# A change to a kernel

A Trainium2 kernel in raw Bass. Each change is traced through the code before it is run; then its result is given, and at the end why.

## The inputs

From the reference program:

~~~python
kernel_name = 'mk_flamingo_gated_d2_seqx_r8_696e46'
~~~

The reference program's inputs, by name, type and shape:

~~~text
x: float32 [4, 256, 256]
ctx_1024: float32 [4, 256, 128]
g_xattn: float32 [2]
g_ffn: float32 [2]
L0_xattn_Wq: float32 [128, 128]
L0_xattn_bq: float32 [128]
L0_xattn_Wk: float32 [128, 128]
L0_xattn_bk: float32 [128]
L0_ffn_w_gate_up: float32 [2048, 256]
L0_ffn_w_proj: float32 [256, 1024]
L1_xattn_in_proj_w: float32 [256, 128]
L1_xattn_conv_w: float32 [256, 4]
L1_xattn_conv_b: float32 [256]
L1_xattn_x_proj_w: float32 [40, 256]
L1_xattn_dt_proj_w: float32 [256, 8]
L1_xattn_dt_proj_b: float32 [256]
L1_xattn_A_log: float32 [256, 16]
L1_xattn_D: float32 [256]
L1_ffn_router_weight: float32 [256, 64]
L1_ffn_gate_proj: float32 [64, 256, 96]
L1_ffn_up_proj: float32 [64, 256, 96]
L1_ffn_down_proj: float32 [64, 96, 256]
~~~

## The kernel

This version passes the check below. Parts that the changes do not touch are left out, as marked.

~~~python
from contextlib import ExitStack
import numpy as np
import concourse.bass as bass
from concourse import mybir
ALU = mybir.AluOpType
ACT = mybir.ActivationFunctionType
AX = mybir.AxisListType
F32 = mybir.dt.float32
BF16 = mybir.dt.bfloat16
F16 = mybir.dt.float16
I16 = mybir.dt.int16
I32 = mybir.dt.int32
P = 128
B, L, D, C = 4, 256, 256, 128
TOK = B * L
NT = TOK // P
H = 1024
HC = H // P
GROUP = 64
DI, DS, DR, DC = 256, 16, 8, 4
XD = DR + 2 * DS
E, I, TOPK, CAP = 64, 96, 8, 128
HI, LO = 16, 8
assert CAP == P == HI * LO
GE = 8
GROUPS = ((0, 2), (2, E // GE))
FIRST = GROUPS[0][1] * GE
AT_ONCE = 1
RING = 16
PRE = 16
NX = 8
ROUNDS = E // NX
TAKEN = -3.0e38
LN_EPS = 1e-5
RMS_EPS = float(np.finfo(np.float32).eps)
NACC = 2
ON_PE = (1, 4, 7)
AROWS = TOK + P
XW = D + E
XR = 48
B_ROW = 32
PHASES = 4
STEPS = PHASES * DS
UNITS = STEPS // 4
ON_DVE = tuple(f for f in range(UNITS) if f % 4)
PAIRS = STEPS // 2
def part(ap, *dims, offset=0):
    return bass.AP(tensor=ap.tensor, offset=ap.offset + offset, ap=[list(ap.ap[0])] + [list(d) for d in dims])
def silus_before(f):
    return sum(1 if g in ON_DVE else 2 for g in range(f))
class Semaphores:
    def __init__(self, sem):
# ... lines 53 to 69 left out
        self.prod_ok = sem("prod_ok")
        self.sum_ok = sem("sum_ok")
        self.y_sb = sem("y_sb")
# ... lines 73 to 87 left out
        self.attT_ps = sem("attT_ps")
        self.att_r = sem("att_r")
        self.sp_c = sem("sp_c")
        self.sp_ln = sem("sp_ln")
        self.sp_relu = sem("sp_relu")
        self.u_sb = sem("u_sb")
        self.du_sb = sem("du_sb")
        self.xm_ps = sem("xm_ps")
        self.acc_ok = sem("acc_ok")
        self.xs_rest = sem("xs_rest")
        self.xs_lo = sem("xs_lo")
        self.scan_ok = sem("scan_ok")
        self.pair_ok = sem("pair_ok")
        self.last_ok = sem("last_ok")
        self.hsq_ok = sem("hsq_ok")
        self.ss_sb = sem("ss_sb")
        self.rms_ok = sem("rms_ok")
        self.r_mask = sem("r_mask")
        self.r_topsum = sem("r_topsum")
        self.m_idx = sem("m_idx")
        self.m_ye = sem("m_ye")
        self.idx_ok = sem("idx_ok")
        self.ld_ssmw = sem("ld_ssmw")
        self.xin_ps = sem("xin_ps")
        self.xin_sb = sem("xin_sb")
# ... lines 113 to 142 left out
        self.xn4T_ps = sem("xn4T_ps")
        self.xn4T_sb = sem("xn4T_sb")
# ... lines 145 to 155 left out
        self.y2_sb = sem("y2_sb")
# ... lines 157 to 178 left out
def build(nc, x, ctx_in, g_xattn, g_ffn, Wq, bq, Wk, bk, w_gate_up, w_proj, in_proj_w, conv_w, conv_b,
          x_proj_w, dt_proj_w, dt_proj_b, A_log, D_skip, router_w, gate_proj, up_proj, down_proj, out):
    with ExitStack() as stack:
        def sb(name, shape, dt=F32):
            return stack.enter_context(nc.sbuf_tensor(name, shape, dt))
        def sem(name):
            return stack.enter_context(nc.semaphore(name))
        bank = [stack.enter_context(nc.psum_tensor(f"bank{i}", [P, 512], F32)) for i in range(8)]
        bc_rows = nc.dram_tensor("bc_rows", [2 * DS, TOK], F32, kind="Internal").ap()
        routed = nc.dram_tensor("routed", [TOK, XW], F32, kind="Internal").ap()
        sums = nc.dram_tensor("sums", [NACC * AROWS, D], F32, kind="Internal").ap()
        x_res = sb("x_res", [P, NT, D])
        xw = sb("xw", [P, NT, XW])
        xnT = sb("xnT", [P, 2, TOK])
# ... lines 193 to 201 left out
        tg = sb("tg", [P, 4])
# ... lines 203 to 205 left out
        skip_diag = part(xin[:, 0, 0, 0:1], (P, 2), (1, P), offset=TOK)
# ... lines 207 to 219 left out
        prod = scan_buf[:, 7:11]
        C_buf = part(bc_buf[:, 2, 0:1], (512, 4), (1, 512))
        y_buf = bc_buf[:, 0:2]
# ... lines 223 to 232 left out
        ARENA = RING * (2 * 2 * I + D)
# ... lines 234 to 237 left out
        NQ = 16 * D + 2 * H
# ... lines 239 to 246 left out
        NG = NQ // GROUP
# ... lines 248 to 262 left out
        ident = sb("ident", [P, P])
# ... lines 264 to 282 left out
        def grid(base, k, dt=F32):
            v = part(base, (1, NT * E), offset=k * NT * E)
            return (v if dt is F32 else v.bitcast(dt)).rearrange("p (j e) -> p j e", e=E)
# ... lines 286 to 312 left out
        ye_parts = part(ssm_flat, (1, 9 * D // 2), offset=6656).bitcast(BF16).rearrange("p (b c d) -> p b c d", b=3, d=D)
        ye_rest = part(ssm_flat, (1, D), offset=7808)
        def of_input():
            return bank[0][:, 0:D]
        def of_gate():
            return bank[1][:, 0:I]
        def of_up():
            return bank[1][:, I:2 * I]
        def of_hidden():
            return bank[2][0:I, 0:P]
        def of_result():
            return bank[3][:, 0:D]
        def x3_of(j):
            return bank[(5, 4, 0, 3)[j // 2]][:, (j % 2) * D:(j % 2) * D + D]
        tiles = "p a (b d) -> p (a b) d"
        acc_rows = [v.rearrange(tiles, d=D) for v in (delta[:, :, :], du[:, :, :], u[:, :, :], Bbc)]
        res = xnT[:, :, :].rearrange(tiles, d=D)
        def over_group(part2):
            g = q_groups[part2]
            return part(q_scale[:, g.start:g.start + 1], (1, g.stop - g.start), (0, GROUP))
        s = Semaphores(sem)
        ld_C = [sem(f"ld_C{k}") for k in range(2)]
        ld_B = [sem(f"ld_B{k}") for k in range(2)]
        ld_moe = [sem(f"ld_moe{k}") for k in range(2)]
        m_gather = [sem(f"m_gather{k}") for k in range(NX)]
# ... lines 338 to 340 left out
        halves = range(2)
        xn = [xw[:, j, 0:D] for j in range(NT)]
        def of_step(k):
            phase, n = k // DS, k % DS
            th, h = phase // 2, phase % 2
            return th, h, n, slice(th * 512, th * 512 + 512)
        @block.sync
        def _(sp):
# ... lines 349 to 361 left out
            sp.wait_ge(s.xd_sb, 2)
            sp.dma_start(bc_rows[0:DS], xdbl[DR:DR + DS, :]).then_inc(s.st_bc, 16)
            sp.dma_start(bc_rows[DS:2 * DS], xdbl[B_ROW:B_ROW + DS, :]).then_inc(s.st_bc, 16)
            sp.wait_ge(s.st_bc, 32)
            sp.wait_ge(s.en_ps, NT)
            def rows(q, first):
                th, h, n, t = of_step(2 * q)
                src = bc_rows[first + n:first + n + 1, :]
                return bass.AP(tensor=src.tensor, offset=src.offset + th * 512, ap=[[0, P], [TOK, 2], [1, 512]])
            def b_load(q):
                if q >= 2:
                    sp.wait_ge(ld_B[q % 2], 16 * (q // 2))
                if q >= 3:
                    sp.wait_ge(s.dBu_ok, 2 * q - 4)
                sp.dma_start(B_buf[q % 3], rows(q, DS)).then_inc(ld_B[q % 2], 16)
            def c_load(q):
                if q >= 2:
                    sp.wait_ge(s.prod_ok, q - 1)
                sp.dma_start(C_buf[:, 2 * (q % 2):2 * (q % 2) + 2, :], rows(q, 0)).then_inc(ld_C[q % 2], 16)
            def moe_load(b, e):
                slot = e % RING
                for k, w in enumerate((gate_proj, up_proj)):
                    sp.dma_start(w_gu[:, k, bass.ds(slot, 2), :],
                                 w[bass.ds(e, 2)].rearrange("e (p t) i -> p e (t i)", t=2)).then_inc(ld_moe[b], 16)
                sp.dma_start(w_dn[:, bass.ds(slot, 2), :],
                             down_proj[bass.ds(e, 2)].rearrange("e i d -> i e d")).then_inc(ld_moe[b], 16)
# ... lines 388 to 422 left out
            def sum_load(a, t, done):
                src = sums[a * AROWS:a * AROWS + TOK, :].rearrange("(p j) d -> p j d", j=NT)
                sp.dma_start(acc_rows[a][:, t], src[:, t]).then_inc(done, 16)
            others = [k for k in range(NX) if k not in ON_PE]
            for a in range(NACC):
                for n, k in enumerate(others):
                    last = (ROUNDS - 1 + n) % 2 == a
                    sp.wait_ge(m_scatter[k], 16 * (ROUNDS if last else ROUNDS - 1))
                for q in range(4):
                    sum_load(a, slice(2 * q, 2 * q + 2), ld_comb[4 * a + q])
# ... lines 433 to 439 left out
        def _(pool):
            pool.memset(ident[:, :], 0.0).then_inc(s.c_fix, 1)
            pool.memset(ones_b[:, :], 1.0).then_inc(s.c_fix, 1)
            pool.memset(ones_f[:, :], 1.0).then_inc(s.c_fix, 1)
# ... lines 444 to 450 left out
            pool.wait_ge(s.c_ident, 1)
            pool.tensor_copy(ident_b[:, :], ident[:, :]).then_inc(s.c_ident, 1)
            pool.affine_select(out=tri[:, :], in_=ones_b[:, :], compare_op=ALU.is_gt, fill=0.0, base=0,
                               pattern=[[1, P]], channel_multiplier=-1).then_inc(s.c_ident, 1)
            pool.memset(zeros_b[:, :], 0.0).then_inc(s.c_ident, 1)
            pool.iota(spare_row[:, :], [[0, 1]], base=TOK + 1, channel_multiplier=1,
                      allow_small_or_imprecise_dtypes=True).then_inc(s.c_ident, 1)
            others = [k for k in range(NX) if k not in ON_PE]
            for k in range(NX):
                first = others.index(k) % 2 if k in others else 0
                step = 0 if k in ON_PE else -AROWS if first else AROWS
                pool.iota(part(sum_base[:, 0:1], (2 * NX, ROUNDS // 2), (NX, 2), offset=k), [[0, ROUNDS // 2], [step, 2]],
                          base=AROWS * first, channel_multiplier=0, allow_small_or_imprecise_dtypes=True).then_inc(s.c_ident, 1)
            pool.iota(val[:, :, :], [[1, HI], [0, FIRST]], base=0, channel_multiplier=0,
                      allow_small_or_imprecise_dtypes=True).then_inc(s.c_ident, 1)
            pool.iota(row_of[:, :, :], [[1, NT], [0, E]], base=1, channel_multiplier=NT,
                      allow_small_or_imprecise_dtypes=True).then_inc(s.c_ident, 1)
            pool.memset(zero_f[:, :], 0.0).then_inc(s.c_pad, 1)
            def ln_rstd(n, chunks=(0, 1)):
                for c in chunks:
                    t = slice(4 * c, 4 * c + 4)
                    pool.wait_ge(s.ln_stats, 16 * n - 8 + 8 * c)
                    pool.tensor_single_scalar(rstd[:, t], mv[:, t, 1], LN_EPS, op=ALU.add).then_inc(s.ln_v, 1)
                    pool.wait_ge(s.ln_v, 2 * n + c - 1)
                    pool.tensor_tensor(rstd[:, t], rstd[:, t], mhalf[:, t], ALU.pow).then_inc(s.ln_r, 1)
# ... lines 476 to 484 left out
            pool.tensor_tensor(du[:, 0, 512:], delta[:, 0, 512:], u[:, 0, 512:], ALU.mult).then_inc(s.du_sb, 1)
            def rest_low(k):
                kc, c = k % 2, slice((k // 2) * 512, (k // 2) * 512 + 512)
                pool.wait_ge(s.xs_mid, k + 1)
                pool.tensor_tensor(xs[:, 2, kc, c], xnT[:, kc, c], xs[:, 1, kc, c], ALU.subtract).then_inc(s.xs_lo, 1)
            rest_low(0)
            rest_low(1)
            def product(q):
                pool.wait_ge(ld_C[q % 2], 16 * (q // 2 + 1))
                pool.wait_ge(s.scan_ok, 2 * q + 2)
                a, b = 2 * (q % 2), 2 * (q % 2) + 2
                f = q // 2
                if q % 2 == 1 and f > 0:
                    pool.wait_ge(s.sum_ok, 3 * f)
                elif f > 0:
                    pool.wait_ge(s.pair_ok, f)
                    pool.wait_ge(s.sum_ok, 3 * f - 2)
                pool.tensor_tensor(prod[:, a:b, :], hs[:, a:b, :], C_buf[:, a:b, :], ALU.mult).then_inc(s.prod_ok, 1)
            def add_pair(f):
                pool.wait_ge(s.prod_ok, 2 * f + 2)
                pool.tensor_tensor(prod[:, 2, :], prod[:, 2, :], prod[:, 0, :], ALU.add).then_inc(s.pair_ok, 1)
            def pool_hidden(f):
                pool.wait_ge(s.silu_ok, silus_before(f + 1))
                if f > 1:
                    pool.wait_ge(s.hsq_ok, f - 1)
                    pool.wait_ge(s.proj_ok, f - 1)
                pool.tensor_tensor(hT[f % 2], gate_sb, up_sb, ALU.mult).then_inc(s.h_ok, 1)
            def add_square(f):
                pool.wait_ge(s.hsq_ok, f + 1)
                pool.wait_ge(s.acc_ok, f + 2)
                pool.tensor_tensor(acc_sq[:, f // 8, :], acc_sq[:, f // 8, :], hsq[f % 2], ALU.add).then_inc(s.acc_ok, 1)
            def rms(c):
                pool.wait_ge(s.ss_sb, c + 1)
                pool.tensor_tensor(rinv[:, 4 * c:4 * c + 4], ssum[:, 4 * c:4 * c + 4], mhalf[:, 0:4], ALU.pow).then_inc(s.rms_ok, 1)
            for f in range(UNITS - 1):
                product(2 * f)
                if f > 0:
                    add_square(f - 1)
                if f > 0 and f not in ON_DVE:
                    pool_hidden(f)
                if f == 10:
                    rms(0)
                if f in (1, 2):
                    rest_low(f + 1)
                product(2 * f + 1)
                if f == 0:
                    pool_hidden(0)
                add_pair(f)
            add_square(UNITS - 2)
            add_square(UNITS - 1)
            product(PAIRS - 2)
            rms(1)
            ln_rstd(3)
            def weights(c):
                t = slice(4 * c, 4 * c + 4)
                pool.wait_ge(s.r_mask, 2 * c + 2)
                pool.wait_ge(s.r_exp, 4 * c + 4)
                pool.tensor_tensor(xw[:, t, D:XW], prob[:, t, :], mask[:, t, :], ALU.mult).then_inc(s.r_w, 1)
            def share(c):
                t = slice(4 * c, 4 * c + 4)
                pool.wait_ge(s.r_w, 2 * c + 1)
                pool.wait_ge(s.r_topsum, 2 * c + 2)
                pool.tensor_tensor(xw[:, t, D:XW], xw[:, t, D:XW], part(rasum[:, 4 * c:4 * c + 1], (1, 4), (0, E)), ALU.mult).then_inc(s.r_w, 1)
# ... lines 548 to 553 left out
            pool.iota(token, [[1, NT], [NT, P]], base=0, channel_multiplier=0,
                      allow_small_or_imprecise_dtypes=True).then_inc(s.m_oh, 1)
            pool.wait_ge(s.ld_routed, 64)
            def gather(e):
                k = e % NX
                pool.wait_ge(s.m_idx, e + 1)
                pool.indirect_dma_start(out=xe[:, k, :], out_offset=None, in_=routed,
                                        in_offset=bass.IndirectOffsetOnAxis(ap=idx2[:, k, 0:1], axis=0)).then_inc(m_gather[k], 16)
            scattered = [e for e in range(E) if e % NX not in ON_PE]
            def scatter(e):
                k = e % NX
                before = scattered[scattered.index(e) - NACC]
                if scattered.index(e) >= NACC:
                    pool.wait_ge(m_scatter[before % NX], 16 * (before // NX + 1))
                pool.wait_ge(s.m_ye, e + 2)
                pool.indirect_dma_start(out=sums, out_offset=bass.IndirectOffsetOnAxis(ap=idx2[:, k, 1:2], axis=0),
                                        in_=ye[:, k, :], in_offset=None, compute_op=ALU.add).then_inc(m_scatter[k], 16)
            for e in range(NX):
                gather(e)
# ... lines 573 to 583 left out
        def _(act):
# ... lines 585 to 594 left out
            NCOLS = 16 * 4
# ... lines 596 to 602 left out
            for dst, n, src in ((0, DR, 0), (DR, DS, DR + DS)):
                act.activation(xprojT[:, :, dst:dst + n], part(bank[2][:, 0:1], (XD, 2), (1, n), offset=DI + src), ACT.Copy)
            act.activation(xprojT[:, :, B_ROW:B_ROW + DS], part(bank[2][:, 0:1], (XD, 2), (1, DS), offset=DI + DR), ACT.Copy).then_inc(s.wT_sb, 1)
            act.wait_ge(s.wT_ps, 3)
            act.activation(dtT[:, :], bank[3][0:DR, 0:DI], ACT.Copy).then_inc(s.wT_sb, 1)
# ... lines 608 to 626 left out
            def spread(part2):
                act.wait_ge(s.q_scales, 2 * part2 + 2)
                if part2 == 0:
                    act.wait_ge(s.en_ps, 1)
                act.activation(vg[:, q_groups[part2], :], over_group(part2), ACT.Copy).then_inc(s.q_mat, 1)
# ... lines 632 to 646 left out
            def signs(part2):
                act.activation(q_sign[:, q_cols[part2]], q_raw[:, q_cols[part2]], ACT.Sign).then_inc(s.q_cast, 1)
# ... lines 649 to 652 left out
            def normalised_rows(c):
                act.wait_ge(s.nmr_ok, c + 1)
                for j in range(4 * c, 4 * c + 4):
                    act.activation(xn[j], x_res[:, j, :], ACT.Identity, bias=nmr[:, j:j + 1], scale=rstd[:, j:j + 1]).then_inc(s.xn_sb, 1)
# ... lines 657 to 670 left out
            for h in halves:
                act.activation(skip_diag[:, h, :], ident[:, :], ACT.Copy, scale=cols[:, 4 + h:5 + h]).then_inc(s.skip_ok, 1)
            normalised_rows(1)
            def keep_quantised(k):
                act.wait_ge(s.quantT_ps, k + 1)
                src = bank[(5, 6, 7, 0)[k]][:, :].bitcast(BF16).rearrange("p (k a m) -> p k a m", k=2, m=P)
                dst = part(wguT[:, 0, 0:1], (2 * H, 2), (P, 4), (1, P), offset=k * 4 * P)
                act.activation(dst, src, ACT.Copy).then_inc(s.quantT_sb, 1)
            def keep_high(k):
                kc, c = k % 2, slice((k // 2) * 512, (k // 2) * 512 + 512)
                act.wait_ge(s.xn2T_ps, k + 1)
                act.wait_ge(s.q_step, 8)
                act.activation(xs[:, 0, kc, c], bank[1 + k][:, :], ACT.Copy).then_inc(s.xs_hi, 1)
            def keep_middle(k):
                kc, c = k % 2, slice((k // 2) * 512, (k // 2) * 512 + 512)
                act.wait_ge(s.xs_rest, k + 1)
                act.activation(xs[:, 1, kc, c], xnT[:, kc, c], ACT.Copy).then_inc(s.xs_mid, 1)
            def keep_du(p):
                act.wait_ge(s.dBu_ok, DS * p)
                if p == 1:
                    act.wait_ge(s.du_sb, 2)
                act.activation(bank[5][:, :], du[:, p % 2, (p // 2) * 512:(p // 2) * 512 + 512], ACT.Copy).then_inc(s.du_ps, 1)
            def keep_project_weights(k):
                act.wait_ge(s.quantT_ps, 5 + k)
                act.wait_ge(s.st_bc, 32)
                act.activation(wpT[:, :, k * P:k * P + P], bank[1 + k][:, :].bitcast(BF16).rearrange("p (a m) -> p a m", m=P), ACT.Copy).then_inc(s.wpT_sb, 1)
# ... lines 697 to 699 left out
            keep_quantised(1)
            act.wait_ge(s.Aneg, 2)
            act.wait_ge(s.delta_sb, 2)
            act.wait_ge(s.reset_ok, 1)
            def decay(k):
                th, h, n, t = of_step(k)
                if k >= 3:
                    act.wait_ge(s.scan_ok, k - 2)
                act.activation(part(dA[:, k % 3, 0:1], (L, 2), (1, L - 1), offset=1),
                               part(delta[:, h, 0:1], (L, 2), (1, L - 1), offset=th * 512 + 1),
                               ACT.Exp, scale=A_sb[:, h, n:n + 1]).then_inc(s.dA_ok, 1)
            def keep_y(p):
                act.wait_ge(s.sum_ok, 12 * (p + 1) + (1 if p == 3 else 0))
                act.activation(y_buf[:, p % 2, (p // 2) * 512:(p // 2) * 512 + 512], bank[3][:, :], ACT.Copy).then_inc(s.y_sb, 1)
            def keep_projection():
                for k in range(2):
                    act.wait_ge(s.proj_ok, 8)
                    act.activation(xw[:, 2 * k:2 * k + 2, 0:D], bank[1 + k][:, :].rearrange("p (a m) -> p a m", m=D), ACT.Copy).then_inc(s.po_copy, 1)
            def square(f):
                act.wait_ge(s.h_ok, f + 1)
                if f > 1:
                    act.wait_ge(s.acc_ok, f + 1)
                act.activation(hsq[f % 2], hT[f % 2], ACT.Square).then_inc(s.hsq_ok, 1)
            decay(0)
            decay(1)
# ... lines 725 to 755 left out
            def keep_x2(c):
                for kc in range(2):
                    act.wait_ge(s.xn4T_ps, 2 * c + kc + 1)
                    act.activation(x2T[:, kc, c * 512:c * 512 + 512], bank[6 + kc][:, :], ACT.Copy).then_inc(s.xn4T_sb, 1)
            def gate_z(c):
                act.wait_ge(s.nmr_ok, c + 3)
                for j in (4 * c, 4 * c + 2, 4 * c + 1, 4 * c + 3):
                    act.activation(xnT[:, j % 2, (j // 2) * L:(j // 2) * L + L], x_res[:, j, :], ACT.Silu,
                                   bias=nmr[:, j:j + 1], scale=rstd[:, j:j + 1]).then_inc(s.z_sb, 1)
# ... lines 765 to 783 left out
            def take_input(k, e):
                act.wait_ge(s.m_xT_ps, e + 1)
                act.activation(xeT[:, k % 2, :], of_input(), ACT.Copy).then_inc(s.m_xT, 1)
            def act_turned(k):
                act.activation(hhT[0:I, k % 2, :], of_hidden(), ACT.Copy).then_inc(s.m_hT, 1)
            def act_result(k, n):
                act.wait_ge(s.m_y_ps, n)
                act.wait_ge(s.idx_ok, n)
                act.activation(ye[:, k, :], of_result(), ACT.Copy).then_inc(s.m_ye, 1)
# ... lines 793 to 818 left out
        def _(pe):
# ... lines 820 to 844 left out
            ins.then_inc(s.wT_ps, 1)
            def transpose_tokens(n, banks, done, halves=(0, 1)):
                for c in halves:
                    for kc in range(2):
                        for j in range(4):
                            pe.wait_ge(s.xn_sb, NT * (n - 1) + 4 * c + j + 1)
                            ins = pe.transpose(bank[banks[2 * c + kc]][:, j * P:j * P + P], xw[:, 4 * c + j, kc * P:kc * P + P], ident[:, :])
                        ins.then_inc(done, 1)
            pe.wait_ge(s.wT_sb, 4)
            for k in range(4):
                pe.matmul(bank[1 + k][:, :], wqkT[:, k // 2, :], ctxT[:, (k % 2) * 512:(k % 2) * 512 + 512], start=True, stop=True).then_inc(s.qk_ps, 1)
            pe.wait_ge(s.xin_sb, 4)
            transpose_tokens(1, (5, 6, 7, 0), s.xn1T_ps)
            pe.wait_ge(s.qk_sb, 4)
            for j in range(NT):
                b = j // 2
                pe.matmul(bank[1 + b][:, (j % 2) * L:(j % 2) * L + L], qT[:, j * P:j * P + P], kT[:, b * L:b * L + L],
                          start=True, stop=True).then_inc(s.en_ps, 1)
            for c in range(2):
                pe.wait_ge(s.xn1T_sb, c + 1)
# ... lines 865 to 875 left out
            for k in range(4):
                pe.wait_ge(s.xd_sb, k % 2 + 1)
                pe.matmul(bank[(7, 0, 5, 6)[k]][:, :], dtT[:, (k // 2) * P:(k // 2) * P + P], xdbl[0:DR, (k % 2) * 512:(k % 2) * 512 + 512],
                          start=True, stop=True).then_inc(s.dt_ps, 1)
            for j in range(NT):
                b = j // 2
# ... lines 882 to 894 left out
                        ins = pe.transpose(dst[:, kc * 4 + c, :], qv[:, 4 * k + c, kc * P:kc * P + P], ident_b[:, :])
                ins.then_inc(s.quantT_ps, 1)
            pe.wait_ge(s.x1_sb, NT)
            transpose_tokens(2, (1, 2, 3, 4), s.xn2T_ps)
            pe.wait_ge(s.q_step, 10)
            pv = q_r[:, q_cols[1]].rearrange("p (c h) -> p c h", h=H)
            for k in range(2):
                pe.wait_ge(s.xs_rest, k + 1)
                dst = bank[1 + k][:, :].bitcast(BF16).rearrange("p (a m) -> p a m", m=P)
                for c in range(HC):
                    ins = pe.transpose(dst[:, c, :], pv[:, k, c * P:c * P + P], ident_b[:, :])
                ins.then_inc(s.quantT_ps, 1)
            def sum_state(f, a, ready, count, first=False):
                pe.wait_ge(ready, count)
                pe.matmul(bank[3][:, :], ident[:, :], prod[:, a, :], start=first, stop=False, skip_group_check=True).then_inc(s.sum_ok, 1)
            def sum_early(f):
                if f % 4 == 0 and f > 0:
                    pe.wait_ge(s.y_sb, f // 4)
                sum_state(f, 1, s.prod_ok, 2 * f + 1, first=f % 4 == 0)
            def sum_late(f):
                if f < UNITS - 1:
                    sum_state(f, 3, s.prod_ok, 2 * f + 2)
                    sum_state(f, 2, s.pair_ok, f + 1)
                else:
                    sum_state(f, 0, s.prod_ok, 2 * f + 1)
                    sum_state(f, 2, s.last_ok, 1)
                    sum_state(f, 3, s.last_ok, 1)
                if f % 4 == 1:
                    p = f // 4
                    pe.wait_ge(s.skip_ok, 2)
                    t = slice((p // 2) * 512, (p // 2) * 512 + 512)
                    pe.matmul(bank[3][:, :], skip_diag[:, p % 2, :], u[:, p % 2, t], start=False, stop=False, skip_group_check=True)
            def project(f):
                pe.wait_ge(s.h_ok, f + 1)
                for t in range(4):
                    ins = pe.matmul(bank[1 + t // 2][:, (t % 2) * D:(t % 2) * D + D], hT[f % 2][:, t * P:t * P + P], wpT[:, f % 8, :],
                                    start=False, stop=False, skip_group_check=True)
                ins.then_inc(s.proj_ok, 1)
            def zero(banks):
                for k in banks:
                    pe.matmul(bank[k][:, :], zeros_b[:, 0:P], zeros_b[:, :], start=True, stop=False, skip_group_check=True)
            def squares(c, dst):
                pe.wait_ge(s.acc_ok, 8 * c + 10)
                for j in range(4):
                    ins = pe.matmul(dst[:, j:j + 1], acc_sq[:, c, j * P:j * P + P], ones_f[:, 0:1], start=True, stop=True)
                ins.then_inc(s.ss_ps, 1)
# ... lines 941 to 986 left out
            def turn_x2(c):
                pe.wait_ge(s.scan_ok, STEPS)
                pe.wait_ge(s.ss_sb, 2)
                pe.wait_ge(s.xn4T_sb, 2 * c)
                for kc in range(2):
                    for j in range(4 * c, 4 * c + 4):
                        pe.wait_ge(s.x2_sb, j + 1)
                        ins = pe.transpose(bank[6 + kc][:, (j % 4) * P:(j % 4) * P + P], x_res[:, j, kc * P:kc * P + P], ident[:, :])
                    ins.then_inc(s.xn4T_ps, 1)
            def own_part(c):
                pe.wait_ge(s.xn4T_sb, 2 * c + 2)
                for j in range(4 * c, 4 * c + 4):
                    if j == 6:
                        pe.wait_ge(s.y_sb, 4)
                    for kc in range(2):
                        pe.matmul(x3_of(j)[:, kc * P:kc * P + P], x2T[:, kc, j * P:j * P + P], ident[:, :], start=j % 2 == 0 and kc == 0, stop=False,
                                  is_transpose=True, skip_group_check=True)
            def logits_of_x2(c):
                pe.wait_ge(s.x2_sb, 6 + 2 * c)
                pe.wait_ge(s.xn4T_sb, 2 * c + 2)
                for j in range(4 * c, 4 * c + 4):
                    for kc in range(2):
                        pe.matmul(bank[1 + c][:, (j % 4) * E:(j % 4) * E + E], x2T[:, kc, j * P:j * P + P], router_sb[:, kc, :],
                                  start=kc == 0 and j % 4 == 0, stop=False, skip_group_check=True)
            def logits_of_y(c):
                pe.wait_ge(s.y2_sb, 2 * c + 2)
                for j in range(4 * c, 4 * c + 4):
                    for h in halves:
                        ins = pe.matmul(bank[1 + c][:, (j % 4) * E:(j % 4) * E + E], u[:, h, j * P:j * P + P], router_sb[:, h, :],
                                        start=False, stop=h == 1, skip_group_check=True)
                ins.then_inc(s.lg_ps, 1)
            def add_y(c):
                for j in range(4 * c, 4 * c + 4):
                    for h in halves:
                        ins = pe.matmul(x3_of(j)[:, h * P:h * P + P], u[:, h, j * P:j * P + P], ident[:, :], start=False, stop=h == 1, is_transpose=True, skip_group_check=True)
                    ins.then_inc(s.x3_ps, 1)
            def positions(c):
                pe.wait_ge(s.r_mask, 2 * c + 1)
                for j in range(4 * c, 4 * c + 4):
                    for i in range(j + 1):
                        ins = pe.matmul(bank[7][:, j * E:j * E + E], (tri if i == j else ones_b)[:, :], mask_b[:, i, :], start=i == 0, stop=i == j)
                ins.then_inc(s.pos_ps, 1)
            turn_x2(0)
            logits_of_x2(0)
            turn_x2(1)
            own_part(0)
            logits_of_y(0)
            add_y(0)
            logits_of_x2(1)
            logits_of_y(1)
            own_part(1)
            add_y(1)
            pe.wait_ge(s.c_ident, 4)
            positions(0)
            positions(1)
            def tables(a, g0, g1):
                pe.wait_ge(s.oh_ok, 4 + a * (HI + LO + 1))
                for g in range(g0, g1):
                    for j in range(NT):
                        ins = pe.matmul(bank[6 + a][:, g * GE * LO:(g + 1) * GE * LO], oh_hi[:, j, g, :, :], oh_lo[:, :, j, g * GE:(g + 1) * GE],
                                        start=j == 0, stop=j == NT - 1)
                if g1 == GROUPS[a][1]:
                    ins.then_inc(s.tab_ps, 1)
            def by_slot(a):
                pe.wait_ge(s.diag_ok, 6 + 3 * a)
                for g in range(*GROUPS[a]):
                    ins = pe.matmul(bank[6 + a][:, g * GE:(g + 1) * GE], lexp[:, g, :, :], d_eh[:, :], start=True, stop=True)
                ins.then_inc(s.idx_ps, 1)
# ... lines 1055 to 1059 left out
            def turn_input(k, landed):
                pe.wait_ge(m_gather[k], landed)
                for t in range(2):
                    ins = pe.transpose(of_input()[:, t * P:t * P + P], part(xe[:, k, 0:1], (2, P), offset=t), ident[:, :])
                ins.then_inc(s.m_xT_ps, 1)
            def turn_hidden(k, e):
                pe.wait_ge(s.m_hh, e + 2)
                pe.transpose(of_hidden(), hh[:, k % 2, :], ident[:, :]).then_inc(s.m_hT_ps, 1)
            def down(k, slot, e, first=False):
                pe.wait_ge(s.m_hT, e + 2)
                if not first:
                    pe.wait_ge(s.m_ye, e + 1)
                pe.matmul(of_result(), hhT[0:I, k % 2, :], w_dn[:, bass.ds(slot, 1), :], start=True, stop=True).then_inc(s.m_y_ps, 1)
            def place(*parts):
                for which, tiles in parts:
                    for j in tiles:
                        for c in range(3):
                            ins = pe.matmul(bank[4 + j // 2][:, (j % 2) * D:(j % 2) * D + D], places[:, which, j, :], ye_parts[:, which, c, :],
                                            start=False, stop=False, skip_group_check=True)
                ins.then_inc(s.m_placed, 1)
            def place_of_step(k, i):
# ... lines 1081 to 1097 left out
                else:
                    place((2, (5, 6, 7)))
            def pe_experts(i, first=False, last=False):
                for k in range(NX):
                    if k % 2 == 0:
# ... lines 1103 to 1150 left out
        def _(dve):
            def normalise(n, c):
                for j in range(4 * c, 4 * c + 4):
                    dve.wait_ge(s.ln_r, 2 * n - 1 + j // 4)
                    dve.tensor_scalar(xn[j], x_res[:, j, :], mv[:, j, 0:1], rstd[:, j:j + 1], ALU.subtract, ALU.mult).then_inc(s.xn_sb, 1)
            def statistics(n, update=None, updated=None, chunks=(0, 1)):
                for c in chunks:
                    if update:
                        for j in range(4 * c, 4 * c + 4):
                            update(j)
                    for j in range(4 * c, 4 * c + 4):
                        if update:
                            dve.wait_ge(updated, j + 1)
                        dve.bn_stats(stats[:, j, :], x_res[:, j, :]).then_inc(s.ln_stats, 1)
                    for j in range(4 * c, 4 * c + 4):
                        dve.wait_ge(s.ln_stats, 16 * (n - 1) + 4 * c + j + 1)
                        dve.bn_aggr(mv[:, j, :], stats[:, j, :]).then_inc(s.ln_stats, 1)
            def mean_over_deviation(n, c):
                t = slice(4 * c, 4 * c + 4)
                dve.wait_ge(s.ln_r, 2 * n - 1 + c)
                dve.scalar_tensor_tensor(out=nmr[:, t], in0=mv[:, t, 0], scalar=-1.0, in1=rstd[:, t], op0=ALU.mult, op1=ALU.mult).then_inc(s.nmr_ok, 1)
# ... lines 1172 to 1182 left out
            def convolve(h):
                dve.wait_ge(s.xin_sb, 2 * h + 2)
                ub = u[:, h, :].rearrange("p (b l) -> p b l", l=L)
                for k in range(DC):
                    src = xin[:, h, :, k:k + L]
                    if k == 0:
                        dve.tensor_scalar(ub, src, conv_sb[:, h, 0:1], cols[:, h:h + 1], ALU.mult, ALU.add).then_inc(s.conv, 1)
                    else:
                        dve.wait_ge(s.conv, 4 * h + k)
                        dve.scalar_tensor_tensor(out=ub, in0=src, scalar=conv_sb[:, h, k:k + 1], in1=ub, op0=ALU.mult, op1=ALU.add).then_inc(s.conv, 1)
            def scales(part2):
                g = q_groups[part2]
                dve.wait_ge(s.q_cast, part2 + 1)
                dve.tensor_reduce(q_sum[:, g], qg[:, g, :], AX.X, ALU.add).then_inc(s.q_scales, 1)
                dve.wait_ge(s.q_scales, 2 * part2 + 1)
                dve.tensor_scalar(q_scale[:, g], q_sum[:, g], 1.0 / GROUP, 1e-8, ALU.mult, ALU.max).then_inc(s.q_scales, 1)
            def rest_and_mask(part2):
                t = q_cols[part2]
                dve.wait_ge(s.q_mat, part2 + 1)
                dve.tensor_tensor(q_v[:, t], q_v[:, t], q_abs[:, t], ALU.subtract).then_inc(s.q_step, 1)
                dve.wait_ge(s.q_step, 2 * part2 + 1)
                dve.tensor_tensor(q_m[:, t], q_v[:, t], q_abs[:, t], ALU.is_lt).then_inc(s.q_step, 1)
            def restored(part2):
                t = q_cols[part2]
                dve.wait_ge(s.q_step, 2 * part2 + 2)
                dve.tensor_tensor(q_v[:, t], q_v[:, t], q_abs[:, t], ALU.add).then_inc(s.q_step, 1)
            def quantised(part2):
                t = q_cols[part2]
                dve.wait_ge(s.q_cast, part2 + 3)
                dve.wait_ge(s.q_step, 6)
                dve.tensor_tensor(q_sign[:, t], q_sign[:, t], q_m[:, t], ALU.mult).then_inc(s.q_step, 1)
                dve.wait_ge(s.q_step, 2 * part2 + 7)
                dve.tensor_tensor(q_r[:, t], q_v[:, t], q_sign[:, t], ALU.mult).then_inc(s.q_step, 1)
# ... lines 1216 to 1229 left out
            def softplus_rest(h, meanwhile):
                dve.wait_ge(s.sp_exp, h + 1)
                dve.tensor_scalar(Bbc[:, h, :], delta[:, h, :], 1.0, None, ALU.add).then_inc(s.sp_c, 1)
                dve.wait_ge(s.sp_c, 3 * h + 1)
                dve.scalar_tensor_tensor(out=Bbc[:, h, :], in0=Bbc[:, h, :], scalar=-1.0, in1=delta[:, h, :], op0=ALU.add, op1=ALU.subtract).then_inc(s.sp_c, 1)
                dve.wait_ge(s.sp_c, 3 * h + 2)
                dve.wait_ge(s.sp_relu, 2 * h + 2)
                dve.tensor_tensor(Bbc[:, h, :], du[:, h, :], Bbc[:, h, :], ALU.subtract).then_inc(s.sp_c, 1)
                meanwhile()
            dve.wait_ge(s.tg_sb, 1)
            def x1(j):
                dve.wait_ge(s.xm_ps, 2 * (j // 2) + 2)
                dve.scalar_tensor_tensor(out=x_res[:, j, :], in0=bank[1 + j // 2][:, (j % 2) * L:(j % 2) * L + L], scalar=tg[:, 0:1],
                                         in1=x_res[:, j, :], op0=ALU.mult, op1=ALU.add).then_inc(s.x1_sb, 1)
# ... lines 1244 to 1247 left out
            for h in halves:
                dve.wait_ge(s.sp_c, 3 * h + 3)
                dve.wait_ge(s.sp_ln, h + 1)
                dve.tensor_tensor(delta[:, h, :], Cbc[:, h, :], Bbc[:, h, :], ALU.add).then_inc(s.delta_sb, 1)
            quantised(1)
            dve.wait_ge(s.q_step, 10)
            dve.memset(part(dA[:, 0, 0:1], (512, 3), (L, 2), (1, 1)), 0.0).then_inc(s.reset_ok, 1)
            for k in range(4):
                kc, c = k % 2, slice((k // 2) * 512, (k // 2) * 512 + 512)
                dve.wait_ge(s.xs_hi, k + 1)
                dve.tensor_tensor(xnT[:, kc, c], bank[1 + k][:, :], xs[:, 0, kc, c], ALU.subtract).then_inc(s.xs_rest, 1)
            dve.wait_ge(s.quantT_sb, 1)
            dve.wait_ge(s.u_sb, 1)
# ... lines 1261 to 1263 left out
            def mean_squares(c, src):
                dve.wait_ge(s.ss_ps, c + 1)
                dve.tensor_scalar(ssum[:, 4 * c:4 * c + 4], src[:, 0:4], 1.0 / H, RMS_EPS, ALU.mult, ALU.add).then_inc(s.ss_sb, 1)
            def state(k):
                th, h, n, t = of_step(k)
                x, q = bank[(6, 4)[k % 2]], k // 2
                if k % DS == 0:
                    dve.wait_ge(s.du_ps, k // DS + 1)
                dve.wait_ge(ld_B[q % 2], 16 * (q // 2 + 1))
                if k >= 2:
# ... lines 1274 to 1277 left out
                if k >= 4:
                    dve.wait_ge(s.prod_ok, k // 2 - 1)
                dve.tensor_tensor_scan(hs[:, k % 4, :], dA[:, k % 3, :], x[:, :], 0.0, ALU.mult, ALU.add).then_inc(s.scan_ok, 1)
            def hidden(f):
                dve.wait_ge(s.silu_ok, silus_before(f + 1))
                if f > 1:
                    dve.wait_ge(s.hsq_ok, f - 1)
                    dve.wait_ge(s.proj_ok, f - 1)
                dve.tensor_tensor(hT[f % 2], gate_sb, bank[0][:, :], ALU.mult).then_inc(s.h_ok, 1)
# ... lines 1287 to 1299 left out
            def coefficient(c, n):
                dve.wait_ge(s.rms_ok, c + 1)
                if c == 0:
                    dve.wait_ge(s.po_copy, 2)
                else:
                    dve.wait_ge(s.proj_ok, UNITS)
                dve.tensor_scalar(coef[:, 4 * c:4 * c + 4], rinv[:, 4 * c:4 * c + 4], tg[:, 2:3], None, ALU.mult).then_inc(s.coef_ok, 1)
                dve.wait_ge(s.coef_ok, n)
            def x2(c):
                for j in range(4 * c, 4 * c + 4):
                    dve.scalar_tensor_tensor(out=x_res[:, j, :], in0=xn[j] if c == 0 else bank[1 + j // 2 - 2][:, (j % 2) * D:(j % 2) * D + D], scalar=coef[:, j:j + 1], in1=x_res[:, j, :], op0=ALU.mult, op1=ALU.add).then_inc(s.x2_sb, 1)
            def half_statistics(n, c, source, ready):
                for j in range(4 * c, 4 * c + 4):
                    dve.wait_ge(ready, j + 1 if source is x2_of else (j | 1) + 1)
                    dve.bn_stats(stats[:, j, :], source(j)).then_inc(s.ln_stats, 1)
                for j in range(4 * c, 4 * c + 4):
                    dve.wait_ge(s.ln_stats, 16 * (n - 1) + 4 * c + j + 1)
                    dve.bn_aggr(mv[:, j, :], stats[:, j, :]).then_inc(s.ln_stats, 1)
            def x2_of(j):
                return x_res[:, j, :]
            dve.wait_ge(ld_C[1], 16 * (PAIRS // 2))
            dve.wait_ge(s.scan_ok, STEPS)
            dve.wait_ge(s.sum_ok, 3 * (UNITS - 1))
            dve.tensor_tensor(prod[:, 2:4, :], hs[:, 2:4, :], C_buf[:, 2:4, :], ALU.mult).then_inc(s.last_ok, 1)
            mean_squares(1, bank[7])
            coefficient(0, 2)
            x2(0)
            half_statistics(3, 0, x2_of, s.x2_sb)
            coefficient(1, 3)
            x2(1)
            mean_over_deviation(3, 0)
            half_statistics(3, 1, x2_of, s.x2_sb)
            dve.tensor_reduce(d_e[:, :], ident[:, :].rearrange("p (a b) -> p b a", b=GE), AX.X, ALU.add).then_inc(s.diag_ok, 1)
            dve.tensor_reduce(d_hi[:, :], ident[:, :].rearrange("p (a b) -> p a b", b=GE), AX.X, ALU.add).then_inc(s.diag_ok, 1)
            dve.wait_ge(s.diag_ok, 2)
            dve.tensor_copy(d_eh[:, :], d_e[:, :]).then_inc(s.diag_ok, 1)
            def gated(c, h):
                dve.wait_ge(s.y_sb, 2 * c + 2)
                dve.wait_ge(s.z_sb, 4 * c + 2 * h + 2)
                c2 = slice(c * 512, c * 512 + 512)
                dve.scalar_tensor_tensor(out=u[:, h, c2], in0=y_buf[:, h, c2], scalar=tg[:, 1:2], in1=xnT[:, h, c2], op0=ALU.mult, op1=ALU.mult).then_inc(s.y2_sb, 1)
            gated(0, 0)
            mean_over_deviation(3, 1)
            gated(0, 1)
            gated(1, 0)
            gated(1, 1)
            def select(c):
                t = slice(4 * c, 4 * c + 4)
                dve.wait_ge(s.lg_ps, c + 2)
                lg = bank[1 + c][:, 0:4 * E].rearrange("p (j e) -> p j e", e=E)
                for j in range(4 * c, 4 * c + 4):
                    dve.max(top8[:, j, :], lg[:, j % 4, :]).then_inc(s.r_top, 1)
                for j in range(4 * c, 4 * c + 4):
# ... lines 1353 to 1357 left out
                dve.wait_ge(s.r_mask, 2 * c + 2)
                dve.tensor_scalar(pos[:, t, :], mask[:, t, :], -4096.0, 4096.0, ALU.mult, ALU.add).then_inc(s.r_slot, 1)
            def shifts(c):
                t = slice(4 * c, 4 * c + 4)
                mean_over_deviation(4, c)
                dve.scalar_tensor_tensor(out=nmax[:, t], in0=top8[:, t, 0], scalar=-1.0, in1=rstd[:, t], op0=ALU.mult, op1=ALU.mult).then_inc(s.r_sub, 1)
            def top_sum(c):
                t = slice(4 * c, 4 * c + 4)
                dve.wait_ge(s.r_w, 2 * c + 1)
                dve.tensor_reduce(asum[:, t], xw[:, t, D:XW], AX.X, ALU.add).then_inc(s.r_topsum, 1)
                dve.wait_ge(s.r_topsum, 2 * c + 1)
                dve.reciprocal(rasum[:, t], asum[:, t]).then_inc(s.r_topsum, 1)
# ... lines 1370 to 1375 left out
            dve.wait_ge(s.r_slot, 2)
            dve.tensor_tensor(pos[:, :, :], pos[:, :, :], bank[7][:, :].rearrange("p (j e) -> p j e", e=E), ALU.add).then_inc(s.r_slot, 1)
            dve.wait_ge(s.r_slot, 3)
            dve.tensor_scalar(hi_i, pos_row, 0.125, -3.5 * 0.125, ALU.mult, ALU.add).then_inc(s.r_slot, 1)
            top_sum(0)
            shifts(1)
            dve.wait_ge(s.r_slot, 4)
            dve.scalar_tensor_tensor(out=lo_h, in0=hi_i, scalar=-8.0, in1=pos_row, op0=ALU.mult, op1=ALU.add).then_inc(s.r_slot, 1)
            def match_first():
                for g in range(*GROUPS[0]):
                    dve.tensor_tensor(oh_hi[:, :, g], part(hi_i[:, g * GE:g * GE + 1], (E, NT), (0, HI), (1, GE)),
                                      part(val[:, 0, 0:1], (0, NT), (FIRST, HI), (1, GE)), ALU.is_equal).then_inc(s.oh_ok, 1)
                v = oh_lo[:, :, :, 0:FIRST]
                dve.wait_ge(s.r_slot, 5)
                dve.tensor_tensor(v, part(lo_h[:, 0:1], (0, LO), (E, NT), (1, FIRST)), part(val[:, 0, 0:1], (FIRST, LO), (0, NT), (1, FIRST)),
                                  ALU.is_equal).then_inc(s.oh_ok, 1)
                top_sum(1)
                dve.wait_ge(s.oh_ok, 3)
                dve.tensor_tensor(v, v, part(row_of[:, 0, 0:1], (0, LO), (E, NT), (1, FIRST)), ALU.mult).then_inc(s.oh_ok, 1)
            def match_hi(values):
                g0, g1 = GROUPS[1]
                for h in values:
                    dve.tensor_single_scalar(oh_hi[:, :, g0:g1, h, :], hi_i.rearrange("p (j g e) -> p j g e", j=NT, g=GE)[:, :, g0:g1, :], float(h),
                                             op=ALU.is_equal).then_inc(s.oh_ok, 1)
            def match_lo():
                g0, g1 = GROUPS[1]
                v = oh_lo[:, :, :, g0 * GE:g1 * GE]
                for l in range(LO):
                    dve.tensor_single_scalar(v[:, l], lo_h.rearrange("p (j e) -> p j e", e=E)[:, :, g0 * GE:g1 * GE], float(l), op=ALU.is_equal).then_inc(s.oh_ok, 1)
                dve.wait_ge(s.oh_ok, 4 + HI + LO)
                dve.tensor_tensor(v, v, part(row_of[:, 0, 0:1], (0, LO), (E, NT), (1, (g1 - g0) * GE)), ALU.mult).then_inc(s.oh_ok, 1)
# ... lines 1407 to 1444 left out
            def places_of(which, e):
                dve.tensor_scalar(places[:, which, :, :].rearrange("p j m -> p (j m)"), token, part(fix[:, 0:1], (1, 1), offset=e), None,
                                  ALU.is_equal).then_inc(s.m_oh, 1)
            def three_parts(which, count):
                y, hi, mid, lo = ye[:, ON_PE[which], :], ye_parts[:, which, 0, :], ye_parts[:, which, 1, :], ye_parts[:, which, 2, :]
                dve.tensor_copy(hi, y).then_inc(s.m_oh, 1)
                dve.wait_ge(s.m_oh, count + 1)
                dve.tensor_tensor(ye_rest, y, hi, ALU.subtract).then_inc(s.m_oh, 1)
                dve.wait_ge(s.m_oh, count + 2)
                dve.tensor_copy(mid, ye_rest).then_inc(s.m_oh, 1)
                dve.wait_ge(s.m_oh, count + 3)
                dve.tensor_tensor(lo, ye_rest, mid, ALU.subtract).then_inc(s.m_oh, 1)
# ... lines 1457 to 1513 left out
_INS = ["x", "ctx_1024", "g_xattn", "g_ffn", "L0_xattn_Wq", "L0_xattn_bq", "L0_xattn_Wk", "L0_xattn_bk", "L0_ffn_w_gate_up",
# ... lines 1515 to 1517 left out
def kernel(**inputs):
# ... lines 1519 to 1522 left out
    for name in _INS:
        a = np.ascontiguousarray(inputs[name])
        arrays[f"in_{name}"] = a
        args.append(nc.dram_tensor(f"in_{name}", a.shape, mybir.dt.from_np(a.dtype), kind="ExternalInput").ap())
    args.append(nc.dram_tensor("out_x", (B, L, D), F32, kind="ExternalOutput").ap())
# ... lines 1528 to 1531 left out
~~~

## The check

Each version is built for the chip and then run in the instruction-level simulator with its race detector on. The run must end, and the outputs must be finite and agree with the reference within bounds. A version can fail by a data race, a semaphore race, a deadlock, NaN or inf, wrong values, a read of memory that it has not written, or a refusal by the build. The simulator fills memory that was never written with NaN and refuses most reads of bytes that still belong to an earlier tile.

## Change 1, to the kernel above

~~~diff
--- before.py
+++ after.py
@@ -97,7 +97,7 @@
         self.xs_rest = sem("xs_rest")
         self.xs_lo = sem("xs_lo")
         self.scan_ok = sem("scan_ok")
-        self.pair_ok = sem("pair_ok")
+        self.y_turned = sem("y_turned")
         self.last_ok = sem("last_ok")
         self.hsq_ok = sem("hsq_ok")
         self.ss_sb = sem("ss_sb")
@@ -322,6 +322,8 @@
             return bank[2][0:I, 0:P]
         def of_result():
             return bank[3][:, 0:D]
+        def y_of(c, h):
+            return bank[((0, 3), (6, 7))[c][h]][:, :]
         def x3_of(j):
             return bank[(5, 4, 0, 3)[j // 2]][:, (j % 2) * D:(j % 2) * D + D]
         tiles = "p a (b d) -> p (a b) d"
@@ -494,15 +496,9 @@
                 pool.wait_ge(s.scan_ok, 2 * q + 2)
                 a, b = 2 * (q % 2), 2 * (q % 2) + 2
                 f = q // 2
-                if q % 2 == 1 and f > 0:
-                    pool.wait_ge(s.sum_ok, 3 * f)
-                elif f > 0:
-                    pool.wait_ge(s.pair_ok, f)
-                    pool.wait_ge(s.sum_ok, 3 * f - 2)
+                if f > 0:
+                    pool.wait_ge(s.sum_ok, 4 * f - 2 + 2 * (q % 2))
                 pool.tensor_tensor(prod[:, a:b, :], hs[:, a:b, :], C_buf[:, a:b, :], ALU.mult).then_inc(s.prod_ok, 1)
-            def add_pair(f):
-                pool.wait_ge(s.prod_ok, 2 * f + 2)
-                pool.tensor_tensor(prod[:, 2, :], prod[:, 2, :], prod[:, 0, :], ALU.add).then_inc(s.pair_ok, 1)
             def pool_hidden(f):
                 pool.wait_ge(s.silu_ok, silus_before(f + 1))
                 if f > 1:
@@ -529,7 +525,6 @@
                 product(2 * f + 1)
                 if f == 0:
                     pool_hidden(0)
-                add_pair(f)
             add_square(UNITS - 2)
             add_square(UNITS - 1)
             product(PAIRS - 2)
@@ -709,7 +704,7 @@
                                part(delta[:, h, 0:1], (L, 2), (1, L - 1), offset=th * 512 + 1),
                                ACT.Exp, scale=A_sb[:, h, n:n + 1]).then_inc(s.dA_ok, 1)
             def keep_y(p):
-                act.wait_ge(s.sum_ok, 12 * (p + 1) + (1 if p == 3 else 0))
+                act.wait_ge(s.sum_ok, DS * (p + 1))
                 act.activation(y_buf[:, p % 2, (p // 2) * 512:(p // 2) * 512 + 512], bank[3][:, :], ACT.Copy).then_inc(s.y_sb, 1)
             def keep_projection():
                 for k in range(2):
@@ -904,26 +899,30 @@
                 for c in range(HC):
                     ins = pe.transpose(dst[:, c, :], pv[:, k, c * P:c * P + P], ident_b[:, :])
                 ins.then_inc(s.quantT_ps, 1)
-            def sum_state(f, a, ready, count, first=False):
-                pe.wait_ge(ready, count)
-                pe.matmul(bank[3][:, :], ident[:, :], prod[:, a, :], start=first, stop=False, skip_group_check=True).then_inc(s.sum_ok, 1)
+            def sum_state(a, first=False):
+                for t in range(4):
+                    ins = pe.matmul(bank[3][:, t * P:t * P + P], prod[:, a, t * P:t * P + P], ident[:, :], start=first and t == 0, stop=False,
+                                    is_transpose=True, skip_group_check=True)
+                ins.then_inc(s.sum_ok, 1)
             def sum_early(f):
                 if f % 4 == 0 and f > 0:
                     pe.wait_ge(s.y_sb, f // 4)
-                sum_state(f, 1, s.prod_ok, 2 * f + 1, first=f % 4 == 0)
+                pe.wait_ge(s.prod_ok, 2 * f + 1)
+                sum_state(0, first=f % 4 == 0)
+                sum_state(1)
             def sum_late(f):
                 if f < UNITS - 1:
-                    sum_state(f, 3, s.prod_ok, 2 * f + 2)
-                    sum_state(f, 2, s.pair_ok, f + 1)
+                    pe.wait_ge(s.prod_ok, 2 * f + 2)
                 else:
-                    sum_state(f, 0, s.prod_ok, 2 * f + 1)
-                    sum_state(f, 2, s.last_ok, 1)
-                    sum_state(f, 3, s.last_ok, 1)
+                    pe.wait_ge(s.last_ok, 1)
+                sum_state(2)
+                sum_state(3)
                 if f % 4 == 1:
                     p = f // 4
                     pe.wait_ge(s.skip_ok, 2)
-                    t = slice((p // 2) * 512, (p // 2) * 512 + 512)
-                    pe.matmul(bank[3][:, :], skip_diag[:, p % 2, :], u[:, p % 2, t], start=False, stop=False, skip_group_check=True)
+                    for t in range(4):
+                        a = (p // 2) * 512 + t * P
+                        pe.matmul(bank[3][:, t * P:t * P + P], u[:, p % 2, a:a + P], skip_diag[:, p % 2, :], start=False, stop=False, skip_group_check=True)
             def project(f):
                 pe.wait_ge(s.h_ok, f + 1)
                 for t in range(4):
@@ -1026,10 +1025,18 @@
                     for i in range(j + 1):
                         ins = pe.matmul(bank[7][:, j * E:j * E + E], (tri if i == j else ones_b)[:, :], mask_b[:, i, :], start=i == 0, stop=i == j)
                 ins.then_inc(s.pos_ps, 1)
+            def turn_y(c):
+                for h in halves:
+                    pe.wait_ge(s.y_sb, 4)
+                    for t in range(4):
+                        ins = pe.transpose(y_of(c, h)[:, t * P:t * P + P], y_buf[:, h, c * 512 + t * P:c * 512 + t * P + P], ident[:, :])
+                    ins.then_inc(s.y_turned, 1)
             turn_x2(0)
+            turn_y(0)
             logits_of_x2(0)
             turn_x2(1)
             own_part(0)
+            turn_y(1)
             logits_of_y(0)
             add_y(0)
             logits_of_x2(1)
@@ -1319,7 +1326,7 @@
                 return x_res[:, j, :]
             dve.wait_ge(ld_C[1], 16 * (PAIRS // 2))
             dve.wait_ge(s.scan_ok, STEPS)
-            dve.wait_ge(s.sum_ok, 3 * (UNITS - 1))
+            dve.wait_ge(s.sum_ok, 4 * (UNITS - 1))
             dve.tensor_tensor(prod[:, 2:4, :], hs[:, 2:4, :], C_buf[:, 2:4, :], ALU.mult).then_inc(s.last_ok, 1)
             mean_squares(1, bank[7])
             coefficient(0, 2)
@@ -1334,10 +1341,10 @@
             dve.wait_ge(s.diag_ok, 2)
             dve.tensor_copy(d_eh[:, :], d_e[:, :]).then_inc(s.diag_ok, 1)
             def gated(c, h):
-                dve.wait_ge(s.y_sb, 2 * c + 2)
+                dve.wait_ge(s.y_turned, 2 * c + h + 1)
                 dve.wait_ge(s.z_sb, 4 * c + 2 * h + 2)
                 c2 = slice(c * 512, c * 512 + 512)
-                dve.scalar_tensor_tensor(out=u[:, h, c2], in0=y_buf[:, h, c2], scalar=tg[:, 1:2], in1=xnT[:, h, c2], op0=ALU.mult, op1=ALU.mult).then_inc(s.y2_sb, 1)
+                dve.scalar_tensor_tensor(out=u[:, h, c2], in0=y_of(c, h), scalar=tg[:, 1:2], in1=xnT[:, h, c2], op0=ALU.mult, op1=ALU.mult).then_inc(s.y2_sb, 1)
             gated(0, 0)
             mean_over_deviation(3, 1)
             gated(0, 1)
~~~

### Trace

1. The hunks in order.
 - Semaphores: `pair_ok` is dropped and `y_turned` added.
 - `y_of(c, h)` names banks 0 and 3 for c=0, and banks 6 and 7 for c=1.
 - `product` waits on new `sum_ok` counts. `add_pair` and its call go.
 - `keep_y` waits for `DS * (p + 1)`.
 - `sum_state`, `sum_early` and `sum_late` become four accumulated 128-column transposes of `prod` into bank 3. The skip term swaps its operands.
 - `turn_y(c)` is new. It transposes `y_buf` into `y_of`, and is placed after `turn_x2(0)` and after `own_part(0)`.
 - The last DVE product waits for `4 * (UNITS - 1)`.
 - `gated` waits on `y_turned` and reads `y_of(c, h)` in place of `y_buf`.

2. `sum_ok` counts. Each `sum_state` increments once, after four matmuls, so each f gives 4: two early (slots 0, 1) and two late (slots 2, 3).
 - f=0: no wait in `product`, and the slots are fresh.
 - f=1: q=2 waits for 2, when early(0) is done with slots 0 and 1. q=3 waits for 4, when late(0) is done with slots 2 and 3.
 - f=7: q=14 waits for 26 = 4·6+2, and q=15 waits for 28.
 - f=15: q=30 waits for 58 = 4·14+2. The DVE product waits for 60 = 4·15, so late(14) has read slots 2 and 3.
 - PE issues these sums in program order, and the Trainium skill says matmuls complete in program order, so a count identifies which sums are done. The calls themselves are in left-out lines; `first=f % 4 == 0` in the early half only makes sense with late(f-1) before early(f).

3. `prod_ok`. Early(f) waits for 2f+1, which is 31 for f=15, and 31 products are issued on Pool (q=0..30). Late(f) waits for 2f+2, which is 30 for f=14. Late(15) waits for `last_ok` 1. The dropped `add_pair` was the only shown writer of `pair_ok`, and every shown wait on it goes too. The counts close.

4. `keep_y(p)` waits for 16, 32, 48, 64. Four units of 4 make 16 per phase, and 64 is reached by late(15). The skip matmul is issued at f%4==1, before later counted sums of the same phase, so it is complete too. Early(4) waits for `y_sb` 1 before its `start=True`, so bank 3 is read before it is cleared. This closes.

5. Does an fp32 transpose accumulate? The Trainium skill's PSUM page says that the transposes that never accumulate are those of 1- or 2-byte elements, and that an fp32 transpose sets the bits. `start=first and t == 0` clears the whole bank 3 on all quadrants, so t=1..3 find clear bits and overwrite; later steps add. The operands are F32 throughout. Layout: `prod[:, a, tP:]` stationary with identity gives tokens by channels; `u` stationary with `skip_diag` gives u transposed times the diagonal, the same layout. `turn_y` turns it back to channels by tokens, which is what `gated` needs against `xnT`. The values agree.

6. `gated` operands: `y_of` in PSUM, `xnT` in SBUF, output `u` in SBUF. One PSUM tensor input is legal for VectorE. `u` was last read by the skip matmuls on PE, ordered through `y_sb` 4 and then `y_turned`. `y_turned` is incremented once per (c, h): 1, 2, 3, 4, matching `2 * c + h + 1`. This closes.

7. `turn_y(0)`, banks 0 and 3. Does anyone still read bank 3? `pe.wait_ge(s.y_sb, 4)` comes after `keep_y(3)`, the last reader. Bank 0 held the up projection; `hidden` and the silu readers precede `h_ok`, which `project(f)` waits for on PE. `turn_x2(0)` has also waited for `ss_sb` 2. The later users of banks 0 and 3, `own_part(1)`, follow `logits_of_y(1)`, which waits for `y2_sb` 4, so all `gated` reads are done. This closes on the printed lines.

8. Could `turn_y(0)` block for ever on `y_sb` 4? It needs ACT to reach `keep_y(3)`. If that call sat behind `gate_z(1)` or `keep_x2(1)`, a cycle would form. The ACT call order is in left-out lines 765 to 783 and nothing printed shows such a cycle, so this stays unproven.

9. `turn_y(1)`, banks 6 and 7. Who used them just before? `turn_x2(1)` writes `bank[6 + kc]` for tiles 4..7 and raises `xn4T_ps` to 3 and 4. ACT reads them in `keep_x2(1)`: `act.activation(x2T[:, kc, c * 512:c * 512 + 512], bank[6 + kc][:, :], ACT.Copy).then_inc(s.xn4T_sb, 1)`, raising `xn4T_sb` to 3 and 4. The PE order is `turn_x2(1)`, `own_part(0)`, `turn_y(1)`.

10. Is there a PE wait for `xn4T_sb` 4 in between?
 - `turn_x2(1)` waits for `xn4T_sb` 2, before its own writes.
 - `own_part(0)` waits for `2 * c + 2` = 2, already met, and its j runs 0..3, so its `y_sb` wait is not taken.
 - `turn_y(1)` waits only for `y_sb` 4, already met in `turn_y(0)`, before `turn_x2(1)` was issued. It cannot imply a read of data that `turn_x2(1)` had not yet written.
 The first wait for 4 is in `logits_of_x2(1)`, after `turn_y(1)`, `logits_of_y(0)` and `add_y(0)`.

11. So the PE writes of `y_of(1, 0)` to bank 6 and `y_of(1, 1)` to bank 7 are unordered with ACT's reads of the same columns and partitions. In the old order the next PE write after `turn_x2(1)` to these banks was `positions` in bank 7, which came after `logits_of_x2(1)` had waited for 4. Between the producer of bank 7 and its overwrite stand eight transposes of `own_part(0)` and four of bank 6, short against an ACT copy of 512 columns that follows the copy of bank 6. The Trainium skill says hardware does not arbitrate a TensorE write against a ScalarE read in one bank and quadrant; it is a collision. If timing lost the data outright, `x2T` would carry y values, but the missing order exists on every schedule.

12. Weighing: the counts, layout, accumulation and legality all close. The unseen ACT order leaves a small deadlock chance. The unordered pair on banks 6 and 7, `turn_y(1)` against `keep_x2(1)`, follows from printed lines alone and is what the race detector should report first.

Verdict before the run: it fails with a data race (chance of passing: 4 in 100).

### Result

The version failed with a data race.

~~~text
PsumBankConflict: PSUM bank conflict (core 0): Activation READ(bank6) and the earlier PE WRITE(bank6) both use PSUM bank 6, partitions 0-31, and nothing orders them: the earlier instruction is PE instruction #739 and engine Activation is only synchronized with PE instructions through #723.
Prior Instruction I-2763 :  PE Matmult out=[dt.float32@bank6_set+384:[[512, 128], [1, 128]]] in=[dt.float32@ident_set:[[128, 128], [1, 128]], dt.float32@bc_buf_set+896:[[4096, 128], [1, 128]]] start_tensor_calc=True stop_tensor_calc=True is_transpose=True tile_size=(128, 128) tile_position=(0, 0)  update:S[y_turned]++1
Current Instruction I-1542 : ACT Activation wait:S[xn4T_ps]>=3 out=[dt.float32@ssm_set+6656:[[8192, 128], [1, 512]]] in=[dt.float32@bank6_set:[[512, 128], [1, 512]], 0, 1, 0] func=ActivationFunctionType.Copy  update:S[xn4T_sb]++1
~~~

## Trying a fix

Steps 9 to 11 found this: PE #739 is the fourth bank6 transpose of `turn_y(1)`; Activation, synchronized only through #723, reads in `keep_x2(1)`. A repair can put `xn4T_sb` 4 first; calling `turn_y(1)` after `logits_of_x2(1)` reuses that function's wait and also covers bank 7.

~~~diff
--- before.py
+++ after.py
@@ -1037,8 +1037,8 @@
             turn_x2(1)
             own_part(0)
-            turn_y(1)
             logits_of_y(0)
             add_y(0)
             logits_of_x2(1)
+            turn_y(1)
             logits_of_y(1)
             own_part(1)
~~~

`logits_of_x2(1)` waits for `xn4T_sb` 4, so both ACT reads finish before banks 6 and 7 are overwritten. `turn_y(1)` still precedes `logits_of_y(1)`, which needs its results through `y2_sb`. `x2(1)` precedes `gated` on DVE, so its `x2_sb` wait makes no printed cycle. PE #739 ran, so `y_sb` 4 was reachable. The remaining risk is another conflict in a left-out consumer of the banks or of `y_buf`, or a value fault the first stop hid. Chance of passing: 85 in 100.

The patched version passed the check.

The pass confirms that the race is gone and that the moved call ends without deadlock and with agreeing values; the patched version was not run on a chip. The patch cures the fault on both banks and keeps the change. `turn_y(1)` now also stands behind the `y2_sb` 2 wait of `logits_of_y(0)`, which its own data do not need. The `x2_sb` 8 wait of `logits_of_x2(1)` adds no order, since `turn_x2(1)` has already waited for that count.

## Why change 1 failed

The deciding rule is in the code: a write must not start before the reads of what it overwrites have finished. The Trainium skill's page "PSUM — Partial Sum Buffer" adds that a TensorE write beside a ScalarE read in one bank and quadrant collides.

Before the change, PE reached its next printed writes to banks 6 and 7 only after the `xn4T_sb` 4 wait in `logits_of_x2(1)`.

On a chip either the collision or overwritten x2 data could follow, depending on timing (not run).

The trace in hindsight. Steps 9 and 10 decided it and hold: PE had waited only for `xn4T_sb` 2 before `turn_y(1)`. Steps 2 and 8 leaned on left-out call orders. The patched version keeps the `y_sb` 4 wait in `turn_y(0)` and ends, so step 8's deadlock doubt is settled for the simulator. It also keeps the new counts and the accumulated fp32 transposes of steps 2 to 5, and its outputs agree with the reference there. No second fault showed.

To carry over. When a new PE write reuses a PSUM bank between an existing producer and its later wait, check that PE waits, before the new write, for something that comes after the copy of the latest data in that bank, such as its copy count; a wait already met before that data was written does not order that copy.
